# A change to a kernel

A Trainium2 kernel in Tile for eight cores. Each change is traced through the code before it is run; then its result is given, and at the end why.

## The inputs

From the reference program:

~~~python
kernel_name = 'mk_decoder_preln_d1_seqx_r4_1612eb'
~~~

The reference program's inputs, by name, type and shape, before any split over the cores:

~~~text
x: bfloat16 [16, 256, 512]
ctx_2048: bfloat16 [16, 256, 512]
L0_attn_Wq: bfloat16 [512, 512]
L0_attn_bq: bfloat16 [512]
L0_attn_Wk: bfloat16 [512, 512]
L0_attn_bk: bfloat16 [512]
L0_attn_Wv: bfloat16 [512, 512]
L0_attn_bv: bfloat16 [512]
L0_attn_Wo: bfloat16 [512, 512]
L0_attn_bo: bfloat16 [512]
L0_attn_slopes: bfloat16 [16]
L0_xattn_ssm_kernel: bfloat16 [32, 512]
L0_xattn_D: bfloat16 [32]
L0_ffn_router_gate: bfloat16 [8, 512]
L0_ffn_expert_gate_up: bfloat16 [8, 512, 512]
L0_ffn_expert_down: bfloat16 [8, 256, 512]
~~~

## The kernel

This version passes the check below. Lines that stand in the diff are not repeated here, as marked.

~~~python
import numpy as np
import ml_dtypes
import concourse.bass as bass
from concourse import mybir
from concourse.replica_groups import get_cc_xor_peer_info
BF = mybir.dt.bfloat16
F32 = mybir.dt.float32
ALU = mybir.AluOpType
ACT = mybir.ActivationFunctionType
GROUPS = [list(range(8))]
EPS = 1e-5
def input_shard_spec():
    c = ("core_a", "core_b", "hbm")
    return {"x": (c, None, None), "ctx_2048": (c, None, None)}
def view(ap, off, dims):
    return bass.AP(ap.tensor, ap.offset + off, [list(ap.ap[0])] + [list(d) for d in dims])
def kernel(tc, ins, outs):
    nc = tc.nc
# ... lines 19 to 59 stand in the diff
            eng.dma_start(out=t[:, 0:2048].rearrange("p (c e) -> p c e", c=4),
                          in_=ins["L0_attn_W" + nm][:, :].rearrange("(c p) e -> p c e", p=128))
# ... lines 62 to 98 stand in the diff
            rs = rot.tile([128, 1], F32, name="rs" + uid, tag="rs", bufs=4)
            nc.vector.bn_stats(out=st[:], in_=src)
            nc.vector.bn_aggr(out=mv[:], in_=st[:])
            nc.vector.tensor_scalar_add(out=mv[:, 1:2], in0=mv[:, 1:2], scalar1=EPS)
            nc.gpsimd.tensor_tensor(out=rs[:], in0=mv[:, 1:2], in1=mhalf[:], op=ALU.pow)
            nc.vector.tensor_scalar(out=dst, in0=src, scalar1=mv[:, 0:1], scalar2=rs[:],
                                    op0=ALU.subtract, op1=ALU.mult)
        cnt = [0]
        def copy(dst, src):
            cnt[0] += 1
            if cnt[0] % 2:
                nc.vector.tensor_copy(out=dst, in_=src)
# ... lines 111 to 288 stand in the diff
                layernorm(xb[:, t, :], q[:], f"b{t}")
                pst = transpose4([q[:, k * 128:(k + 1) * 128] for k in range(4)], "trq")
                to_ext(qx, pst, b, ib)
        def xattn(b):
            for half in range(2):
                t = b * 2 + half
                PR = [t4(f"PR{n}")[:, 0:2048].rearrange("p (t l h i) -> p t h l i", t=4, l=4, i=8) for n in range(2)]
                Yb = Y[:, half * 16:(half + 1) * 16, :, b, :]
                qb = qx[:, half * 16:(half + 1) * 16, :, b, :]
                for d in range(1, 5):
                    nc.vector.tensor_mul(out=PR[0][:, d - 1], in0=Yb[:, :, :, 8 * d:8 * d + 8], in1=qb[:, :, :, d:d + 8])
                nc.vector.tensor_mul(out=PR[1][:, 0], in0=Yb[:, :, :, 0:8], in1=qb[:, :, :, 0:8])
                for d in range(1, 4):
                    nc.vector.tensor_mul(out=PR[1][:, d, :, :, d:8], in0=Yb[:, :, :, 8 * d:8 * d + 8 - d],
# ... lines 303 to 309 stand in the diff
                        nc.tensor.matmul(ps[:, lb * 128:(lb + 1) * 128], lhsT=lt, rhs=ident,
                                         start=(k == 0), stop=(k == 7))
                nc.vector.tensor_add(out=xb[:, t, :], in0=ps[:], in1=xb[:, t, :])
# ... lines 313 to 322 stand in the diff
                m8 = rot.tile([128, 8], F32, name="m8", tag="m8", bufs=4)
                nc.vector.max(out=m8[:], in_=lg[:])
                dd = rot.tile([128, 4], F32, name="dd", tag="dd", bufs=4)
                nc.vector.tensor_sub(out=dd[:, 0:1], in0=m8[:, 0:1], in1=m8[:, 1:2])
                nc.scalar.activation(out=dd[:, 1:2], in_=dd[:, 0:1], func=ACT.Tanh, scale=0.5)
                nc.vector.tensor_scalar(out=dd[:, 2:3], in0=dd[:, 1:2], scalar1=-0.5, scalar2=0.5, op0=ALU.mult, op1=ALU.add)
                g1 = rot.tile([128, 8], F32, name="g1", tag="g1", bufs=4)
                g2 = rot.tile([128, 8], F32, name="g2", tag="g2", bufs=4)
                nc.vector.tensor_scalar(out=g1[:], in0=lg[:], scalar1=m8[:, 1:2], scalar2=dd[:, 2:3], op0=ALU.is_ge, op1=ALU.mult)
# ... lines 332 to 370 stand in the diff
                if r == 0:
                    cc.wait_entry_barrier(synchronizes=[])
                    n = 0
                    for k in range(1, 8):
                        n += bin(get_cc_xor_peer_info(arm.logical + k, k, node_id_4=arm.node_id_4).peer_dma_mask).count("1")
                    cc.wait_inc(cc.sems[b], n, acquire=[gat[b]])
                    for k in range(1, 8):
                        nc.sync.dma_start(out=out[2 * k + b, :, :].rearrange("(h p) e -> p h e", p=128),
                                          in_=gat[b, k].rearrange("p (t e) -> p t e", t=2))
                else:
                    peer = get_cc_xor_peer_info(arm.logical, r, node_id_4=arm.node_id_4)
                    cc.remote_dma(gat[b, r], o[:, 2 * b:2 * b + 2, :].rearrange("p t e -> p (t e)"),
                                  remote_sem=cc.sems[b], pid=peer.peer_pid,
# ... lines 384 to 396 stand in the diff
~~~

## The check

Each version is built for the chip and then run in the instruction-level simulator with its race detector on. The run must end, and the outputs must be finite and agree with the reference within bounds. A version can fail by a data race, a semaphore race, a deadlock, NaN or inf, wrong values, a read of memory that it has not written, or a refusal by the build. The simulator fills memory that was never written with NaN and refuses most reads of bytes that still belong to an earlier tile. Tile gives a tile its slot at its first write; tiles of one tag take their slots in the order in which the code first writes them, while other ready work may be reordered; a deadlock over slots is found when the kernel is built.

## Change 1, to the kernel above

~~~diff
--- before.py
+++ after.py
@@ -19,41 +19,37 @@
     out = outs[0]
     X = ins["x"][:, :, :].rearrange("b (h p) e -> p (b h) e", p=128)
     C = ins["ctx_2048"][:, :, :].rearrange("b (h p) e -> p (b h) e", p=128)
-    ident_np = np.eye(128, dtype=np.float32)
     j = np.arange(128)[:, None]
-    i = np.arange(256)[None, :]
-    A_np = np.concatenate([-np.abs(i - j), -np.abs(i - j - 128)], axis=1).astype(np.float32)
-    const_np = np.concatenate([ident_np, A_np], axis=1).astype(ml_dtypes.bfloat16)
+    x3 = np.arange(384)[None, :]
+    const_np = np.concatenate([np.eye(128), -np.abs(j - x3 + 128)], axis=1).astype(ml_dtypes.bfloat16)
     const_d = nc.inline_tensor(const_np, name="const_ia")
     sel_np = np.zeros((8, 8, 128), np.float32)
     for e in range(8):
         sel_np[e, e, :] = 1.0
-    selr_np = np.zeros((128, 4, 128), np.float32)
-    for r in range(4):
-        for f in range(4):
-            selr_np[32 * r + f, f, :] = 1.0
-    selr_d = nc.inline_tensor(selr_np.reshape(128, 512).astype(ml_dtypes.bfloat16), name="const_selr")
     sel_d = nc.inline_tensor(sel_np.reshape(8, 1024).astype(ml_dtypes.bfloat16), name="const_sel")
     kpad_d = nc.dram_tensor("kpad", [32, 640], BF)
     with tc.sbuf_pool(name="one", bufs=1) as one, \
-         tc.sbuf_pool(name="s4", bufs=11) as s4, \
+         tc.sbuf_pool(name="s4", bufs=10) as s4, \
          tc.sbuf_pool(name="rot", bufs=2) as rot, \
          tc.sbuf_pool(name="small", bufs=1) as small, \
          tc.tile_pool(name="dr", bufs=1, space=bass.MemoryType.DRAM) as dr, \
-         tc.psum_pool(name="pbig", bufs=2) as pbig, \
-         tc.psum_pool(name="pacc", bufs=2) as pacc, \
-         tc.psum_pool(name="pmm", bufs=2) as pmm:
+         tc.psum_pool(name="psc", bufs=3) as psc, \
+         tc.psum_pool(name="ptp", bufs=2) as ptp, \
+         tc.psum_pool(name="pac", bufs=3) as pac:
         def t4(name):
             return s4.tile([128, 2112], BF, name=name, tag="s4k")
-        def mmt(dt=F32, name="mm"):
-            return pmm.tile([128, 512], F32, name=name, tag="mm") if dt == F32 else pmm.tile([128, 512], BF, name=name, tag="mm")
+        def sc(name):
+            return psc.tile([128, 512], F32, name=name, tag="sc")
+        def acc(name):
+            return pac.tile([128, 512], F32, name=name, tag="acc")
+        def tp(name, dt=BF):
+            return ptp.tile([128, 512], dt, name=name, tag="tp")
         xt = one.tile([128, 4, 512], BF, name="xt")
-        for b in range(2):
-            nc.sync.dma_start(out=xt[:, 2 * b:2 * b + 2, :], in_=X[:, 2 * b:2 * b + 2, :])
-        cst = one.tile([128, 640], BF, name="cst")
+        nc.sync.dma_start(out=xt[:, 0:2, :], in_=X[:, 0:2, :])
+        cst = one.tile([128, 512], BF, name="cst")
         nc.scalar.dma_start(out=cst[:], in_=const_d[:, :])
         ident = cst[:, 0:128]
-        A = cst[:, 128:640]
+        A = cst[:, 128:512]
         wn = {}
         def load_w(nm, eng):
             t = t4("wn" + nm)
@@ -62,37 +58,36 @@
             wn[nm] = t[:, 0:2048].rearrange("p (c e) -> p c e", c=4)
         load_w("q", nc.scalar)
         load_w("k", nc.sync)
-        kp = small.tile([32, 640], BF, name="kp")
-        dcol = small.tile([32, 1], BF, name="dcol")
-        nc.gpsimd.memset(kp[:, 0:128], 0.0)
-        nc.sync.dma_start(out=kp[:, 128:640], in_=ins["L0_xattn_ssm_kernel"][:, :])
-        nc.sync.dma_start(out=dcol[:], in_=ins["L0_xattn_D"][:].rearrange("(p o) -> p o", o=1))
         brow = small.tile([8, 128], BF, name="brow")
         nc.scalar.dma_start(out=brow[0:4, :], in_=ins["L0_attn_bq"][:].rearrange("(c p) -> c p", p=128))
         nc.scalar.dma_start(out=brow[4:8, :], in_=ins["L0_attn_bk"][:].rearrange("(c p) -> c p", p=128))
         slp = small.tile([128, 16], BF, name="slp")
         nc.scalar.dma_start(out=slp[:], in_=ins["L0_attn_slopes"][:].partition_broadcast(128))
-        load_w("v", nc.scalar)
+        load_w("v", nc.sync)
+        bv = small.tile([128, 512], BF, name="bv")
+        nc.scalar.dma_start(out=bv[:], in_=ins["L0_attn_bv"][:].partition_broadcast(128))
+        nc.sync.dma_start(out=xt[:, 2:4, :], in_=X[:, 2:4, :])
+        kp = small.tile([32, 640], BF, name="kp")
+        dcol = small.tile([32, 1], BF, name="dcol")
+        nc.gpsimd.memset(kp[:, 0:128], 0.0)
+        nc.scalar.dma_start(out=kp[:, 128:640], in_=ins["L0_xattn_ssm_kernel"][:, :])
+        nc.scalar.dma_start(out=dcol[:], in_=ins["L0_xattn_D"][:].rearrange("(p o) -> p o", o=1))
         ct = rot.tile([128, 4, 512], BF, name="ct", tag="ct", bufs=1)
         nc.sync.dma_start(out=ct[:], in_=C)
-        bv = small.tile([128, 512], BF, name="bv")
-        nc.scalar.dma_start(out=bv[:], in_=ins["L0_attn_bv"][:].partition_broadcast(128))
+        rg = small.tile([8, 512], BF, name="rg")
+        nc.scalar.dma_start(out=rg[:], in_=ins["L0_ffn_router_gate"][:, :])
         bo = small.tile([128, 512], BF, name="bo")
         nc.scalar.dma_start(out=bo[:], in_=ins["L0_attn_bo"][:].partition_broadcast(128))
-        rg = small.tile([8, 512], BF, name="rg")
-        nc.scalar.dma_start(out=rg[:], in_=ins["L0_ffn_router_gate"][:, :])
         sel = small.tile([8, 8, 128], BF, name="sel")
         nc.scalar.dma_start(out=sel[:], in_=sel_d[:, :].rearrange("k (e m) -> k e m", e=8))
-        selr = small.tile([128, 4, 128], BF, name="selr")
-        nc.scalar.dma_start(out=selr[:], in_=selr_d[:, :].rearrange("k (e m) -> k e m", e=4))
         nc.vector.tensor_add(out=kp[:, 128:129], in0=kp[:, 128:129], in1=dcol[:])
         nc.sync.dma_start(out=kpad_d[:, :], in_=kp[:])
-        load_w("o", nc.scalar)
+        load_w("o", nc.sync)
         mhalf = small.tile([128, 1], F32, name="mhalf")
         nc.vector.memset(mhalf[:], -0.5)
-        SI = one.tile([128, 16, 128], BF, name="SI")
-        nc.gpsimd.tensor_mul(out=SI[:], in0=view(ident, 0, [[0, 16], [1, 128]]),
-                             in1=view(slp[:], 0, [[1, 16], [0, 128]]))
+        slf = small.tile([128, 16], F32, name="slf")
+        nc.vector.tensor_copy(out=slf[:], in_=slp[:])
+        BI = one.tile([128, 16, 384], F32, name="BI")
         def layernorm(src, dst, uid):
             st = rot.tile([128, 6], F32, name="st" + uid, tag="st", bufs=4)
             mv = rot.tile([128, 2], F32, name="mv" + uid, tag="mv", bufs=4)
@@ -111,178 +106,149 @@
             else:
                 nc.scalar.copy(out=dst, in_=src)
         def transpose4(srcs, name):
-            ps = mmt(BF, name)
+            ps = tp(name)
             for k in range(4):
                 nc.tensor.transpose(out=ps[:, k * 128:(k + 1) * 128], in_=srcs[k], identity=ident)
             return ps
         xT = t4("xT")[:, 0:2048].rearrange("p (c t) -> p c t", c=4)
-        for t in range(4):
-            xh = rot.tile([128, 512], BF, name="xh", tag="ln", bufs=3)
-            layernorm(xt[:, t, :], xh[:], f"a{t}")
-            ps = transpose4([xh[:, k * 128:(k + 1) * 128] for k in range(4)], "trx")
-            copy(xT[:, :, t * 128:(t + 1) * 128], ps[:].rearrange("p (c t) -> p c t", c=4))
         xb = one.tile([128, 4, 512], F32, name="xb")
-        for t in range(4):
-            nc.gpsimd.tensor_add(out=xb[:, t, :], in0=xt[:, t, :], in1=bo[:])
-        def make_wT(nm):
-            w = wn[nm]
-            wT = t4("wT" + nm)[:, 0:2048].rearrange("p (c t) -> p c t", c=4)
-            for eb in range(4):
-                ps = transpose4([w[:, fb, eb * 128:(eb + 1) * 128] for fb in range(4)], "trw")
-                copy(wT[:, eb, :], ps[:])
-            return wT
-        psb = pmm.tile([128, 512], BF, name="psb", tag="mm")
-        nc.tensor.transpose(out=psb[:, 0:8], in_=brow[:], identity=ident[0:8, 0:8])
-        for k in range(4):
-            nc.tensor.transpose(out=psb[:, 8 + 8 * k:16 + 8 * k], in_=rg[:, k * 128:(k + 1) * 128], identity=ident[0:8, 0:8])
-        bcol = small.tile([128, 8], F32, name="bcol")
-        nc.vector.tensor_copy(out=bcol[:], in_=psb[:, 0:8])
-        rT = small.tile([128, 4, 8], BF, name="rT")
-        nc.vector.tensor_copy(out=rT[:].rearrange("p a b -> p (a b)"), in_=psb[:, 8:40])
+        def ln1(b):
+            for t in range(2 * b, 2 * b + 2):
+                xh = rot.tile([128, 512], BF, name="xh", tag="ln", bufs=3)
+                layernorm(xt[:, t, :], xh[:], f"a{t}")
+                ps = transpose4([xh[:, k * 128:(k + 1) * 128] for k in range(4)], "trx")
+                copy(xT[:, :, t * 128:(t + 1) * 128], ps[:].rearrange("p (c t) -> p c t", c=4))
+        wT = {}
+        def make_wT(nm, fb):
+            if fb == 0:
+                wT[nm] = t4("wT" + nm)[:, 0:2048].rearrange("p (c t) -> p c t", c=4)
+            ps = transpose4([wn[nm][:, fb, eb * 128:(eb + 1) * 128] for eb in range(4)], "trw")
+            copy(wT[nm][:, :, fb * 128:(fb + 1) * 128], ps[:].rearrange("p (c t) -> p c t", c=4))
         SC = 32.0 ** -0.5
         QT = t4("QT")[:, 0:2048].rearrange("p (c t) -> p c t", c=4)
         KT = t4("KT")[:, 0:2048].rearrange("p (c t) -> p c t", c=4)
-        wqT = make_wT("q")
-        for fb in range(4):
-            ps = pacc.tile([128, 512], F32, name="psq", tag="acc")
-            for eb in range(4):
-                nc.tensor.matmul(ps[:], lhsT=wqT[:, eb, fb * 128:(fb + 1) * 128], rhs=xT[:, eb, :],
-                                 start=(eb == 0), stop=(eb == 3))
-            nc.vector.tensor_scalar(out=QT[:, fb, :], in0=ps[:], scalar1=bcol[:, fb:fb + 1], scalar2=SC,
-                                    op0=ALU.add, op1=ALU.mult)
-        wkT = make_wT("k")
-        for fb in range(4):
-            ps = pacc.tile([128, 512], F32, name="psk", tag="acc")
-            for eb in range(4):
-                nc.tensor.matmul(ps[:], lhsT=wkT[:, eb, fb * 128:(fb + 1) * 128], rhs=xT[:, eb, :],
-                                 start=(eb == 0), stop=(eb == 3))
-            nc.scalar.activation(out=KT[:, fb, :], in_=ps[:], func=ACT.Identity, bias=bcol[:, 4 + fb:5 + fb])
         V = t4("V")[:, 0:2112].rearrange("p (t h d) -> p t h d", t=4, h=16)
-        nc.gpsimd.memset(V[:, :, :, 32:33], 1.0)
-        wvT = make_wT("v")
-        for t in range(4):
-            ps = pacc.tile([128, 512], F32, name="psv", tag="acc")
-            for eb in range(4):
-                nc.tensor.matmul(ps[:], lhsT=xT[:, eb, t * 128:(t + 1) * 128], rhs=wvT[:, eb, :],
-                                 start=(eb == 0), stop=(eb == 3))
-            nc.vector.tensor_add(out=V[:, t, :, 0:32], in0=ps[:].rearrange("p (h d) -> p h d", h=16),
-                                 in1=bv[:].rearrange("p (h d) -> p h d", h=16))
+        bcol = small.tile([128, 8], F32, name="bcol")
+        rT = small.tile([128, 4, 8], BF, name="rT")
+        def qk(b, fb):
+            if b == 0:
+                make_wT("q", fb)
+                make_wT("k", fb)
+            ps = sc("psqk")
+            for k, nm in enumerate("qk"):
+                for eb in range(4):
+                    nc.tensor.matmul(ps[:, k * 256:(k + 1) * 256], lhsT=wT[nm][:, eb, fb * 128:(fb + 1) * 128],
+                                     rhs=xT[:, eb, b * 256:(b + 1) * 256], start=(eb == 0), stop=(eb == 3))
+            nc.vector.tensor_scalar(out=QT[:, fb, b * 256:(b + 1) * 256], in0=ps[:, 0:256], scalar1=bcol[:, fb:fb + 1],
+                                    scalar2=SC, op0=ALU.add, op1=ALU.mult)
+            nc.scalar.activation(out=KT[:, fb, b * 256:(b + 1) * 256], in_=ps[:, 256:512], func=ACT.Identity,
+                                 bias=bcol[:, 4 + fb:5 + fb])
+        def vproj(b):
+            for t in range(2 * b, 2 * b + 2):
+                ps = acc("psv")
+                for eb in range(4):
+                    nc.tensor.matmul(ps[:], lhsT=xT[:, eb, t * 128:(t + 1) * 128], rhs=wT["v"][:, eb, :],
+                                     start=(eb == 0), stop=(eb == 3))
+                nc.vector.tensor_add(out=V[:, t, :, 0:32], in0=ps[:].rearrange("p (h d) -> p h d", h=16),
+                                     in1=bv[:].rearrange("p (h d) -> p h d", h=16))
+        def bias_strip(h):
+            nc.vector.tensor_scalar(out=BI[:, h, :], in0=A, scalar1=slf[:, h:h + 1], scalar2=None, op0=ALU.mult)
         def to_ext(dst, ps, b, half):
             src = ps[:].rearrange("p (l h i) -> p l h i", l=4, h=16)
             d = dst[:, half * 16:(half + 1) * 16, :, b, :].rearrange("p h l i -> p l h i")
             copy(d[:, :, :, 0:8], src)
             nc.gpsimd.tensor_copy(out=d[:, :, :, 8:12], in_=d[:, :, :, 0:4])
         cx = one.tile([128, 32, 4, 2, 12], BF, name="cx")
-        for t in range(4):
-            cr = rot.tile([128, 512], BF, name="cr", tag="cr", bufs=2)
-            nc.gpsimd.tensor_copy(out=cr[:], in_=view(ct[:, t, :], 511, [[-1, 512]]))
-            ps = transpose4([cr[:, (3 - k) * 128:(4 - k) * 128] for k in range(4)], "trc")
-            to_ext(cx, ps, t // 2, t % 2)
         Y = one.tile([128, 32, 4, 2, 40], BF, name="Y")
-        NCH = 4
+        NCH = 8
         HC = 32 // NCH
-        for ch in range(NCH):
-            T = rot.tile([128, HC, 512], BF, name="T", tag="T", bufs=2)
-            nc.sync.dma_start(out=T[:], in_=bass.AP(kpad_d[:, :].tensor, ch * HC * 640 + 1,
-                                                    [[1, 128], [640, HC], [1, 512]]))
-            kv = rot.tile([128, HC, 4, 2, 40], BF, name="kv", tag="kv", bufs=2)
-            for mb in range(4):
-                for b in range(2):
-                    cs = cx[:, ch * HC:(ch + 1) * HC, mb, b, :]
-                    nc.vector.tensor_mul(
-                        out=kv[:, :, mb, b, :].rearrange("p h (d i) -> p h d i", d=5),
-                        in0=view(cs, 0, [[96, HC], [0, 5], [1, 8]]),
-                        in1=view(cs, 0, [[96, HC], [1, 5], [1, 8]]))
-            for hp in range(HC // 2):
-                ps = pbig.tile([128, 2, 512], F32, name="psy", tag="big")
-                for hh in range(2):
-                    h = hp * 2 + hh
-                    kvh = kv[:, h].rearrange("p m b c -> p (m b c)")
-                    for d in range(4):
-                        nc.tensor.matmul(ps[:, hh, d * 80:320], lhsT=T[:, h, d * 128:(d + 1) * 128],
-                                         rhs=kvh[:, 0:(4 - d) * 80], start=(d == 0), stop=(d == 3))
-                hg = ch * HC + hp * 2
-                nc.scalar.copy(out=Y[:, hg:hg + 2].rearrange("p h l b c -> p h (l b c)"), in_=ps[:, :, 0:320])
+        Ts = {}
+        def load_T(ch):
+            Ts[ch] = rot.tile([128, HC, 512], BF, name="T", tag="T", bufs=2)
+            nc.sync.dma_start(out=Ts[ch][:], in_=bass.AP(kpad_d[:, :].tensor, ch * HC * 640 + 1,
+                                                         [[1, 128], [640, HC], [1, 512]]))
+        def context():
+            for t in range(4):
+                cr = rot.tile([128, 512], BF, name="cr", tag="cr", bufs=2)
+                nc.gpsimd.tensor_copy(out=cr[:], in_=view(ct[:, t, :], 511, [[-1, 512]]))
+                ps = transpose4([cr[:, (3 - k) * 128:(4 - k) * 128] for k in range(4)], "trc")
+                to_ext(cx, ps, t // 2, t % 2)
+        def conv(ch):
+            T = Ts[ch]
+            for hh in range(HC):
+                h = ch * HC + hh
+                kv = rot.tile([128, 8, 5, 8], BF, name="kv", tag="kv", bufs=3)
+                eng = nc.vector if h % 3 == 0 else nc.gpsimd
+                ch_ = cx[:, h]
+                eng.tensor_mul(out=kv[:], in0=view(ch_, 0, [[12, 8], [0, 5], [1, 8]]),
+                               in1=view(ch_, 0, [[12, 8], [1, 5], [1, 8]]))
+                kvh = kv[:].rearrange("p m d i -> p (m d i)")
+                ps = acc("psy")
+                for d in range(4):
+                    nc.tensor.matmul(ps[:, d * 80:320], lhsT=T[:, hh, d * 128:(d + 1) * 128],
+                                     rhs=kvh[:, 0:(4 - d) * 80], start=(d == 0), stop=(d == 3))
+                nc.scalar.copy(out=Y[:, h].rearrange("p l b c -> p (l b c)"), in_=ps[:, 0:320])
         Wgu = one.tile([128, 8, 4, 512], BF, name="Wgu")
         Wd = one.tile([128, 8, 2, 512], BF, name="Wd")
-        for e in range(8):
-            nc.sync.dma_start(out=Wgu[:, e], in_=ins["L0_ffn_expert_gate_up"][e].rearrange("(c p) n -> p c n", p=128))
-            nc.sync.dma_start(out=Wd[:, e], in_=ins["L0_ffn_expert_down"][e].rearrange("(c p) n -> p c n", p=128))
-        woT = make_wT("o")
-        ctxT = t4("ctxT")[:, 0:2048].rearrange("p (c t) -> p c t", c=4)
+        def load_ffn():
+            for e in range(8):
+                nc.sync.dma_start(out=Wgu[:, e], in_=ins["L0_ffn_expert_gate_up"][e].rearrange("(c p) n -> p c n", p=128))
+                nc.sync.dma_start(out=Wd[:, e], in_=ins["L0_ffn_expert_down"][e].rearrange("(c p) n -> p c n", p=128))
         qx = one.tile([128, 32, 4, 2, 12], BF, name="qx")
-        hsT = t4("hsT")[:, 0:2048].rearrange("p (c t) -> p c t", c=4)
         w8 = small.tile([128, 4, 8], BF, name="w8")
         o = xt
         gat = dr.tile([2, 8, 128, 1024], BF, name="gat")
-        def scores(ps, L, R, b, half, hp, last):
-            for hh in range(2):
-                h = half * 8 + hp * 2 + hh
-                nc.tensor.matmul(ps[:, hh].rearrange("p a b -> p (a b)"), lhsT=SI[:, h, :], rhs=A,
-                                 start=True, stop=False, skip_group_check=True)
-            for blk in range(2):
-                for hh in range(2):
-                    h = half * 8 + hp * 2 + hh
-                    r, fb = (h % 4) * 32, h // 4
-                    nc.tensor.matmul(ps[:, hh, blk, :],
-                                     lhsT=L[r:r + 32, fb, b * 256 + blk * 128: b * 256 + (blk + 1) * 128],
-                                     rhs=R[r:r + 32, fb, b * 256:(b + 1) * 256],
-                                     start=False, stop=(last and blk == 1), skip_group_check=True)
-        def attention(b):
-            for half in range(2):
-                mz = rot.tile([128, 2, 128], BF, name="mz", tag="mz", bufs=2)
-                nc.gpsimd.memset(mz[:], 0.0)
-                for hp in range(4):
-                    ps = pbig.tile([128, 2, 2, 256], F32, name="psm", tag="big")
-                    scores(ps, QT, KT, b, half, hp, True)
-                    h0 = half * 8 + hp * 2
-                    nc.vector.tensor_reduce(out=view(mz[:], 32 * (h0 % 4) + h0 // 4, [[32, 2], [128, 2]]),
-                                            in_=ps[:], axis=mybir.AxisListType.X, op=ALU.max, negate=True)
-                pst = mmt(BF, "trm")
-                for ib in range(2):
-                    nc.tensor.transpose(out=pst[:, ib * 128:(ib + 1) * 128], in_=mz[:, ib, :], identity=ident)
-                mT = rot.tile([128, 256], BF, name="mT", tag="mT", bufs=2)
-                nc.vector.tensor_copy(out=mT[:], in_=pst[:, 0:256])
-                O = [pacc.tile([128, 512], F32, name=f"O{ib}", tag="acc") for ib in range(2)]
-                for hp in range(4):
-                    ps = pbig.tile([128, 2, 2, 256], F32, name="pss", tag="big")
-                    scores(ps, KT, QT, b, half, hp, False)
-                    for hh in range(2):
-                        h = half * 8 + hp * 2 + hh
-                        r, fb = (h % 4) * 32, h // 4
-                        nc.tensor.matmul(ps[:, hh].rearrange("p a b -> p (a b)"), lhsT=selr[r:r + 32, fb, :],
-                                         rhs=view(mT[r:r + 32, :], 0, [[0, 2], [1, 256]]),
-                                         start=False, stop=True, skip_group_check=True)
-                    P = rot.tile([128, 2, 2, 256], BF, name="P", tag="P", bufs=2)
-                    nc.scalar.activation(out=P[:], in_=ps[:], func=ACT.Exp)
-                    for hh in range(2):
-                        h = half * 8 + hp * 2 + hh
-                        hl = hp * 2 + hh
-                        for ib in range(2):
-                            for jb in range(2):
-                                nc.tensor.matmul(O[ib][:, hl * 33:(hl + 1) * 33],
-                                                 lhsT=P[:, hh, jb, ib * 128:(ib + 1) * 128],
-                                                 rhs=V[:, b * 2 + jb, h, :],
-                                                 start=(jb == 0), stop=(jb == 1))
-                for ib in range(2):
-                    t = b * 2 + ib
-                    o3 = O[ib][:, 0:264].rearrange("p (h d) -> p h d", h=8)
-                    rec = rot.tile([128, 8], F32, name="rec", tag="rec", bufs=4)
-                    nc.vector.reciprocal(out=rec[:], in_=o3[:, :, 32])
-                    cth = rot.tile([128, 256], BF, name="cth", tag="cth", bufs=3)
-                    nc.vector.tensor_mul(out=cth[:].rearrange("p (h d) -> p h d", h=8), in0=o3[:, :, 0:32],
-                                         in1=view(rec[:], 0, [[1, 8], [0, 32]]))
-                    pst = mmt(BF, "trctx")
-                    for k in range(2):
-                        nc.tensor.transpose(out=pst[:, k * 128:(k + 1) * 128], in_=cth[:, k * 128:(k + 1) * 128], identity=ident)
-                    copy(ctxT[:, half * 2:half * 2 + 2, t * 128:(t + 1) * 128],
-                         pst[:, 0:256].rearrange("p (c t) -> p c t", c=2))
+        late = {}
+        def late_tiles():
+            late["ctxT"] = t4("ctxT")[:, 0:2048].rearrange("p (c t) -> p c t", c=4)
+            late["hsT"] = t4("hsT")[:, 0:2048].rearrange("p (c t) -> p c t", c=4)
+        def attn_head(b, g, k, O):
+            h = g * 4 + k
+            r = k * 32
+            ps = sc("pss")
+            S = rot.tile([128, 2, 256], F32, name="S", tag="S", bufs=3)
+            P = rot.tile([128, 2, 256], BF, name="P", tag="P", bufs=3)
+            mn = rot.tile([128, 2], F32, name="mn", tag="mn", bufs=6)
+            for ib in range(2):
+                nc.tensor.matmul(ps[:, ib * 256:(ib + 1) * 256],
+                                 lhsT=QT[r:r + 32, g, b * 256 + ib * 128: b * 256 + (ib + 1) * 128],
+                                 rhs=KT[r:r + 32, g, b * 256:(b + 1) * 256], start=True, stop=True)
+            for ib in range(2):
+                nc.vector.tensor_tensor_reduce(out=S[:, ib, :], in0=ps[:, ib * 256:(ib + 1) * 256],
+                                               in1=BI[:, h, 128 - 128 * ib:384 - 128 * ib], scale=-1.0, scalar=3.0e38,
+                                               op0=ALU.add, op1=ALU.min, accum_out=mn[:, ib:ib + 1])
+                nc.scalar.activation(out=P[:, ib, :], in_=S[:, ib, :], func=ACT.Exp, scale=-1.0, bias=mn[:, ib:ib + 1])
+            pt = tp("ptr")
+            for ib in range(2):
+                for jb in range(2):
+                    nc.tensor.transpose(out=pt[:, (ib * 2 + jb) * 128:(ib * 2 + jb + 1) * 128],
+                                        in_=P[:, ib, jb * 128:(jb + 1) * 128], identity=ident)
+            PT = rot.tile([128, 4, 128], BF, name="PT", tag="PT", bufs=3)
+            copy(PT[:].rearrange("p a b -> p (a b)"), pt[:])
+            for ib in range(2):
+                for jb in range(2):
+                    nc.tensor.matmul(O[:, (ib * 4 + k) * 33:(ib * 4 + k + 1) * 33], lhsT=PT[:, ib * 2 + jb, :],
+                                     rhs=V[:, b * 2 + jb, h, :], start=(jb == 0), stop=(jb == 1))
+        def attn_group(b, g):
+            O = acc("O")
+            for k in range(4):
+                attn_head(b, g, k, O)
+            o3 = O[:, 0:264].rearrange("p (h d) -> p h d", h=8)
+            rec = rot.tile([128, 8], F32, name="rec", tag="rec", bufs=4)
+            nc.vector.reciprocal(out=rec[:], in_=o3[:, :, 32])
+            cth = rot.tile([128, 256], BF, name="cth", tag="cth", bufs=3)
+            nc.vector.tensor_mul(out=cth[:].rearrange("p (h d) -> p h d", h=8), in0=o3[:, :, 0:32],
+                                 in1=view(rec[:], 0, [[1, 8], [0, 32]]))
+            pst = tp("trctx")
+            for ib in range(2):
+                nc.tensor.transpose(out=pst[:, ib * 128:(ib + 1) * 128], in_=cth[:, ib * 128:(ib + 1) * 128], identity=ident)
+            copy(late["ctxT"][:, g, b * 256:(b + 1) * 256], pst[:, 0:256])
         def post_attn(b):
             for ib in range(2):
                 t = b * 2 + ib
-                ps = pacc.tile([128, 512], F32, name="pso", tag="acc")
+                ps = acc("pso")
                 for eb in range(4):
-                    nc.tensor.matmul(ps[:], lhsT=ctxT[:, eb, t * 128:(t + 1) * 128], rhs=woT[:, eb, :],
+                    nc.tensor.matmul(ps[:], lhsT=late["ctxT"][:, eb, t * 128:(t + 1) * 128], rhs=wT["o"][:, eb, :],
                                      start=(eb == 0), stop=(eb == 3))
                 nc.vector.tensor_add(out=xb[:, t, :], in0=ps[:], in1=xb[:, t, :])
                 q = rot.tile([128, 512], BF, name="q", tag="ln", bufs=3)
@@ -303,7 +269,7 @@
                                          in1=qb[:, :, :, 0:8 - d])
                     nc.vector.tensor_mul(out=PR[1][:, d, :, :, 0:d], in0=Yb[:, :, :, 8 * d + 8 - d:8 * d + 8],
                                          in1=qb[:, :, :, 8 - d:8])
-                ps = pacc.tile([128, 512], F32, name="psx", tag="acc")
+                ps = acc("psx")
                 for lb in range(4):
                     for k in range(8):
                         lt = PR[k // 4][:, k % 4, :, lb, :].rearrange("p h i -> p (h i)")
@@ -313,10 +279,10 @@
                 hs = rot.tile([128, 512], BF, name="hs", tag="ln", bufs=3)
                 layernorm(xb[:, t, :], hs[:], f"c{t}")
                 pst = transpose4([hs[:, k * 128:(k + 1) * 128] for k in range(4)], "trh")
-                copy(hsT[:, :, t * 128:(t + 1) * 128], pst[:].rearrange("p (c t) -> p c t", c=4))
-                psl = mmt(F32, "psl")
+                copy(late["hsT"][:, :, t * 128:(t + 1) * 128], pst[:].rearrange("p (c t) -> p c t", c=4))
+                psl = tp("psl", F32)
                 for fb in range(4):
-                    nc.tensor.matmul(psl[:, 0:8], lhsT=hsT[:, fb, t * 128:(t + 1) * 128], rhs=rT[:, fb, :],
+                    nc.tensor.matmul(psl[:, 0:8], lhsT=late["hsT"][:, fb, t * 128:(t + 1) * 128], rhs=rT[:, fb, :],
                                      start=(fb == 0), stop=(fb == 3))
                 lg = rot.tile([128, 8], F32, name="lg", tag="lg", bufs=4)
                 nc.vector.tensor_copy(out=lg[:], in_=psl[:, 0:8])
@@ -332,39 +298,42 @@
                 nc.vector.tensor_scalar(out=g2[:], in0=lg[:], scalar1=m8[:, 0:1], scalar2=dd[:, 1:2], op0=ALU.is_ge, op1=ALU.mult)
                 nc.vector.tensor_add(out=w8[:, t, :], in0=g1[:], in1=g2[:])
         def moe(b):
-            psw = mmt(BF, "psw")
+            psw = tp("psw")
             for tt in range(2):
                 nc.tensor.transpose(out=psw[0:8, tt * 128:(tt + 1) * 128], in_=w8[:, 2 * b + tt, :], identity=ident)
-            wT = rot.tile([8, 256], BF, name="wT8", tag="wT8", bufs=2)
-            nc.vector.tensor_copy(out=wT[:], in_=psw[0:8, 0:256])
+            wT8 = rot.tile([8, 256], BF, name="wT8", tag="wT8", bufs=2)
+            nc.vector.tensor_copy(out=wT8[:], in_=psw[0:8, 0:256])
             wb = t4("wb")[:, 0:2048].rearrange("p (e t) -> p e t", e=8)
             for e2 in range(4):
-                ps = mmt(F32, "psb")
+                ps = tp("psb", F32)
                 for k in range(2):
-                    nc.tensor.matmul(ps[:, k * 256:(k + 1) * 256], lhsT=sel[:, 2 * e2 + k, :], rhs=wT[:], start=True, stop=True)
-                nc.scalar.copy(out=wb[:, 2 * e2:2 * e2 + 2, :], in_=ps[:].rearrange("p (e t) -> p e t", e=2))
-            acc = [pacc.tile([128, 512], F32, name=f"acc{tt}", tag="acc") for tt in range(2)]
+                    nc.tensor.matmul(ps[:, k * 256:(k + 1) * 256], lhsT=sel[:, 2 * e2 + k, :], rhs=wT8[:], start=True, stop=True)
+                nc.scalar.mul(out=wb[:, 2 * e2:2 * e2 + 2, :], in_=ps[:].rearrange("p (e t) -> p e t", e=2), mul=0.5)
+            ac = [acc(f"acc{tt}") for tt in range(2)]
             for e in range(8):
-                ps = pbig.tile([128, 2, 2, 256], F32, name="psg", tag="big")
-                for gu in range(2):
-                    for blk in range(2):
+                for blk in range(2):
+                    ps = sc("psg")
+                    for gu in range(2):
                         for fb in range(4):
-                            nc.tensor.matmul(ps[:, gu, blk, :],
+                            nc.tensor.matmul(ps[:, gu * 256:(gu + 1) * 256],
                                              lhsT=Wgu[:, e, fb, blk * 256 + gu: blk * 256 + 256: 2],
-                                             rhs=hsT[:, fb, b * 256:(b + 1) * 256],
+                                             rhs=late["hsT"][:, fb, b * 256:(b + 1) * 256],
                                              start=(fb == 0), stop=(fb == 3))
-                sg = rot.tile([128, 2, 256], BF, name="sg", tag="sg", bufs=2)
-                nc.scalar.activation(out=sg[:], in_=ps[:, 0], func=ACT.Silu)
-                nc.vector.tensor_mul(out=sg[:], in0=sg[:], in1=view(wb[:, e, :], 0, [[0, 2], [1, 256]]))
-                h = rot.tile([128, 2, 256], BF, name="h", tag="h", bufs=2)
-                nc.vector.tensor_mul(out=h[:], in0=ps[:, 1], in1=sg[:])
-                for tt in range(2):
-                    for blk in range(2):
-                        nc.tensor.matmul(acc[tt][:], lhsT=h[:, blk, tt * 128:(tt + 1) * 128], rhs=Wd[:, e, blk, :],
+                    th = rot.tile([128, 256], F32, name="th", tag="th", bufs=3)
+                    nc.scalar.activation(out=th[:], in_=ps[:, 0:256], func=ACT.Tanh, scale=0.5)
+                    sg = rot.tile([128, 256], BF, name="sg", tag="sg", bufs=3)
+                    nc.vector.scalar_tensor_tensor(out=sg[:], in0=th[:], scalar=1.0, in1=ps[:, 0:256],
+                                                   op0=ALU.add, op1=ALU.mult)
+                    sw = rot.tile([128, 256], BF, name="sw", tag="sw", bufs=3)
+                    nc.gpsimd.tensor_mul(out=sw[:], in0=sg[:], in1=wb[:, e, :])
+                    h = rot.tile([128, 256], BF, name="h", tag="h", bufs=3)
+                    nc.vector.tensor_mul(out=h[:], in0=ps[:, 256:512], in1=sw[:])
+                    for tt in range(2):
+                        nc.tensor.matmul(ac[tt][:], lhsT=h[:, tt * 128:(tt + 1) * 128], rhs=Wd[:, e, blk, :],
                                          start=(e == 0 and blk == 0), stop=(e == 7 and blk == 1))
             for tt in range(2):
                 t = 2 * b + tt
-                nc.vector.tensor_add(out=o[:, t, :], in0=acc[tt][:], in1=xb[:, t, :])
+                nc.vector.tensor_add(out=o[:, t, :], in0=ac[tt][:], in1=xb[:, t, :])
         def send_out(cc, b):
             for arm in tc.SwitchCoreId([mybir.EngineType.Pool, mybir.EngineType.SP]):
                 r = arm.logical % 8
@@ -384,13 +353,50 @@
                                   routing_id=peer.peer_routing_id, dma_engine_mask=peer.peer_dma_mask)
             nc.scalar.dma_start(out=out[b, :, :].rearrange("(h p) e -> p h e", p=128), in_=o[:, 2 * b:2 * b + 2, :])
         with tc.collective(replica_groups=GROUPS, shared_outs=[gat[:]], sems=2) as cc:
-            attention(0)
+            ln1(0)
+            psb = tp("psb0")
+            nc.tensor.transpose(out=psb[:, 0:8], in_=brow[:], identity=ident[0:8, 0:8])
+            for k in range(4):
+                nc.tensor.transpose(out=psb[:, 8 + 8 * k:16 + 8 * k], in_=rg[:, k * 128:(k + 1) * 128], identity=ident[0:8, 0:8])
+            nc.vector.tensor_copy(out=bcol[:], in_=psb[:, 0:8])
+            nc.vector.tensor_copy(out=rT[:].rearrange("p a b -> p (a b)"), in_=psb[:, 8:40])
+            nc.gpsimd.memset(V[:, :, :, 32:33], 1.0)
+            qk(0, 0)
+            for h in range(4):
+                bias_strip(h)
+            for fb in range(4):
+                make_wT("v", fb)
+            vproj(0)
+            late_tiles()
+            for g in range(4):
+                if g:
+                    qk(0, g)
+                    for h in range(4):
+                        bias_strip(4 * g + h)
+                attn_group(0, g)
+            for ch in range(2):
+                load_T(ch)
+            load_ffn()
+            ln1(1)
+            for t in range(4):
+                nc.gpsimd.tensor_add(out=xb[:, t, :], in0=xt[:, t, :], in1=bo[:])
+            for fb in range(4):
+                make_wT("o", fb)
+            context()
             post_attn(0)
+            for ch in range(NCH):
+                if ch >= 2:
+                    load_T(ch)
+                conv(ch)
+            for fb in range(4):
+                qk(1, fb)
+            vproj(1)
             xattn(0)
-            attention(1)
+            for g in range(4):
+                attn_group(1, g)
             post_attn(1)
-            xattn(1)
             moe(0)
             send_out(cc, 0)
+            xattn(1)
             moe(1)
             send_out(cc, 1)
~~~

### Trace

1. Hunks in order.
 - Constants: `const_np` becomes identity plus a 384-wide strip, `cst` is 512 wide, `selr` goes.
 - Pools: `s4` 11 to 10 buffers; PSUM becomes `psc` 3, `ptp` 2, `pac` 3.
 - Loads: reordered over the sync and scalar queues; `slf` and `BI` replace `SI`.
 - Projection: `make_wT` works per `fb`, `qk` per batch and `fb`, `vproj` per batch.
 - Convolution: eight chunks, `kv` per head, part on GpSimd.
 - Attention: scores, `tensor_tensor_reduce`, Exp, transpose of P, product with V.
 - xattn: new PSUM names, `late["hsT"]`.
 - moe: Tanh form of Silu, weights halved.
 - Main: all phases now run inside `tc.collective` in a new order.

2. Strip indices. Column x of `A` holds -|j - x + 128|. For ib=0 the slice is 128:384, so x = 128+i and the value is -|j-i|. For ib=1 it is 0:256, x = i, value -|j+128-i|. Row j of block ib is query 128·ib + j, so both agree with the bias, and 384 columns suffice. `A = cst[:, 128:512]` is 384 wide.

3. PSUM banks. Each [128,512] F32 tile is 2 KiB, and a BF tile is padded to a bank. 3+2+3 = 8, the whole of PSUM. It fits.

4. SBUF total, since `BI` alone is 24576 bytes.
 - `one`: xt 4096, cst 1024, BI 24576, xb 8192, cx 6144, Y 20480, Wgu 32768, Wd 16384, qx 6144: 119808.
 - `s4`: 10 × 4224 = 42240, running 162048.
 - `rot`, large tags: ln 3072, ct 4096, cr 2048, T 8192, kv 1920, S 6144, P 3072, PT 3072, cth 1536, th 3072, sg, sw and h 1536 each, wT8 1024: 41856, running 203904.
 - `small`, rounded to 32 bytes: 6976, running 210880.
 - Small `rot` tags at 32 bytes a slot: st, mv, rs, rec, lg, m8, dd, g1, g2 at 128 each and mn 192: 1344.
 The total is 212224. The Trainium skill's SBUF page gives about 208 KiB usable, 212992 bytes. About 768 bytes remain. It fits on that figure, narrowly, and the figure is approximate. An eleventh `s4` slot would not have fitted.

5. With `s4` one slot shorter and phases reordered, does the tag `s4k` still turn over? List its tiles by first write in the code.
 - 1 `wnq`, 2 `wnk`, 3 `wnv`, 4 `wno`: all four `load_w` DMAs stand before the body.
 - 5 `xT`: `copy(xT[:, :, t * 128:...` in `ln1(0)`.
 - 6 `V`: `nc.gpsimd.memset(V[:, :, :, 32:33], 1.0)`.
 - 7 `wTq`, 8 `wTk`: in `qk(0, 0)`.
 - 9 `QT`, 10 `KT`: the two evacuations in `qk(0, 0)`.
 - 11 `wTv`: the copy in `make_wT("v", 0)`.
 Ten slots are taken when the eleventh tile asks.

6. Which of the ten can be released before `wTv` is written?
 - `wnq` and `wnk` are read one `fb` at a time; the last reads are `make_wT("q", 3)` and `make_wT("k", 3)` in `qk(0, 3)`, after the v block in the code.
 - `wnv` is read until `make_wT("v", 3)`, part of the same block.
 - `wno` is read by `make_wT("o", fb)`, after all of attention(0).
 - `xT`, `wTq`, `wTk`, `QT`, `KT` and `V` are read up to batch 1.
 So no release comes from earlier code. The only way out is for later ready work, such as `qk(0, 1)` to `qk(0, 3)`, to be moved ahead of the stalled copy.

7. Can that work move ahead? `qk(0, 1)` starts with `make_wT("q", 1)`, whose `transpose4` writes a tile of tag `tp` with two slots. The order of first writes in that tag is: four transposes... of `trx`, correction: `ln1(0)` has t=0 and 1, hence two `trx`, then `psb0`, q0, k0, v0, v1, v2, v3, then the `qk(0, 1)` tiles.
 - v0: the PE transposes read `wnv` and fill one `tp` slot; its `copy` into `wTv` needs an `s4k` slot and stops.
 - v1: the second `tp` slot fills; its copy writes the same `wTv` and stops.
 - v2: needs a `tp` slot; v0 and v1 still hold both.
 - q1 stands after v2 and v3 in the tag, so it cannot take a slot first, and both slots are held anyway.

8. The cycle therefore is: `wTv` waits for the release of `wnq` (one candidate, like `wnk`); `wnq` is released after the transposes of `make_wT("q", 3)`; these need a `tp` slot behind v0 to v3; v0's `tp` tile is released by the copy into `wTv`. Could another candidate break it? `wnv` needs v2 and v3 transposed, blocked by the same two slots. `wno` needs `tp` tiles later still. `xT` needs `qk(1, 3)` and `vproj(1)`, the latter reading `wTv`. `V` waits for `vproj`, which reads `wTv`. Nothing breaks it. No choice of engine or queue order helps, because the two tag orders are fixed.

9. Would a later first write jump the queue in `s4k`? The next is `ctxT` in `attn_group(0, 0)`, behind `wTv` in the tag and in need of a slot itself. It offers no way out.

10. Remaining places, briefly.
 - `kv` view: `cx[:, h]` has m stride 24 and b stride 12, so `[12, 8]` walks (m, b) rightly; 40 elements each gives 80 per m, matching `d * 80`.
 - GpSimd operands: `cx`, `sg`, `wb` and `mhalf` are all SBUF, so the PSUM ban is respected.
 - `tensor_tensor_reduce` reads one PSUM and one SBUF tensor; one PSUM input is legal. Its scale -1 with min makes `mn` the negated maximum, and Exp of -S + `mn` is the shifted softmax.
 - Groups in `O` share a bank. Each pair jb=0,1 ends before the next opens; the PSUM page says `first_mm` clears bits, not data, so finished columns survive.
 - Tanh form: 0.5·x·(1+tanh(x/2)) is Silu, the 0.5 sitting in `wb`.
 - `late["ctxT"]` is set by `late_tiles()` before `attn_group(0, 0)`.

11. Weighing. The slot cycle in steps 5 to 8 holds on every schedule and is met while the kernel is being built. The SBUF margin in step 4 is thin, and a refusal for space is the lesser possibility. No value fault was found. The forecast is a deadlock over slots, with `wTv` waiting for `s4k` while the `tp` slots hold its own sources.

Verdict before the run: it deadlocks (chance of passing: 5 in 100).

### Result

The version deadlocked.

~~~text
concourse.bass_interp.DeadlockException: Deadlock detected!
Tile cr_831 (needed by I-832, InstTensorCopy from kernel.py::173) is waiting for a slot of tag 'cr' (without tag= or offset=, a tile's tag is its name) of pool 'rot' (bufs=2); all of that tag's slots are held by cr_813, cr_822.
Tile trw_255 (needed by I-256, InstMatmult from kernel.py::111) is waiting for a slot of tag 'tp' of pool 'ptp' (bufs=2); all of that tag's slots are held by trw_243, trw_249.
Tile wTv_242 (needed by I-254, InstTensorCopy from kernel.py::107) is waiting for a slot of tag 's4k' of pool 's4' (bufs=10); all of that tag's slots are held by KT_160, QT_159, V_161, wTk_220, wTq_213, wnk_123, wno_150, wnq_121, wnv_130, xT_157.
Tile P_347 (needed by I-352, InstActivation from kernel.py::220) is waiting for a slot of tag 'P' (without tag= or offset=, a tile's tag is its name) of pool 'rot' (bufs=3); all of that tag's slots are held by P_284, P_305, P_326.
Tile T_957 (needed by I-958, InstDMACopy from kernel.py::168) is waiting for a slot of tag 'T' (without tag= or offset=, a tile's tag is its name) of pool 'rot' (bufs=2); all of that tag's slots are held by T_734, T_736.
If the tiles on a line above must be live at the same time, raise bufs= for their tag or give some of them another tag.
Core 0, ins I-257, InstMatmult from kernel.py::111 deadlocked waiting for instruction I-256, InstMatmult from kernel.py::111 to start in instruction I-257
Core 0, ins I-258, InstMatmult from kernel.py::111 deadlocked waiting for instruction I-256, InstMatmult from kernel.py::111 to start in instruction I-258
Core 0, ins I-260, InstTensorCopy from kernel.py::105 deadlocked waiting for instruction I-259, InstMatmult from kernel.py::111 to complete in instruction I-260
Core 0, ins I-260, InstTensorCopy from kernel.py::105 deadlocked waiting for instruction I-256, InstMatmult from kernel.py::111 to complete in instruction I-260
[cut]
~~~

## Trying a fix

Steps 5 to 8 found it. wTv_242 needs an `s4k` slot, all ten held; trw_243 and trw_249 hold both `tp` slots, so trw_255 waits. wnq_121 and wnk_123 are freed only by transposes behind them, which must come before `make_wT("v", 0)`.

~~~diff
--- before.py
+++ after.py
@@ -132,7 +132,8 @@
         rT = small.tile([128, 4, 8], BF, name="rT")
         def qk(b, fb):
-            if b == 0:
-                make_wT("q", fb)
-                make_wT("k", fb)
+            if b == 0 and fb == 0:
+                for f in range(4):
+                    make_wT("q", f)
+                    make_wT("k", f)
             ps = sc("psqk")
             for k, nm in enumerate("qk"):
~~~

All of `wnq` and `wnk` is now read before the v block, so `wTv` takes one slot and `ctxT` the other. `wTo` follows `wnv`, the first `PR` tile follows `wno`, and `wTq`, `wTk`, `xT` and `wTv` end before the rest need slots. No space is added; step 4's margin of 768 bytes stays. The remaining risk is a value fault or race that the deadlock hid. Chance of passing: 83 in 100.

The patched version passed the check.

The run confirms that the early transposes let the build finish, and the check found no second fault; it was not on a chip. The patch cures the fault for the check. It gives up interleaving the later `q` and `k` weight transposes with attention of batch 0; the projections stay interleaved. "Must come before" is too strong: delaying `load_w("o", nc.sync)` would also leave `wTv` a slot.

## Why change 1 failed

The rule, from the message and Tile's slot order, is that a tag's tiles take slots in the order of their first writes. A release helps only if it can be reached without the tile that waits for it. The kernel before the change also loaded `wno` early, but it had `bufs=11`, and each whole `make_wT` for q and k ended the reads of its source before the v block.

On a chip. The build stops while the instructions are being ordered, so no program exists and nothing reaches a chip.

The trace in hindsight. Steps 5 to 8 decided it: their ten holders are exactly the ten in the message, and the two stuck `tp` tiles are v0 and v1. Step 7 first wrote "four transposes" and corrected itself to two `trx` tiles, but its order of the `tp` tag is still false at one place. After v3 come the four `ptr` tiles and the `trctx` tile of `attn_group(0, 0)`, since the loop calls `qk(0, g)` only for g above 0; the tiles of `qk(0, 1)` follow those. This puts `qk(0, 1)` further back in the tag and leaves the verdict as it was.

The byte sum in step 4 recounts to 212224, leaving 768 of 212992, though that limit is an approximate figure. The failing version did not settle the values. The patched version has the same pools, strip, attention and mixture code, and it passed, so the space sufficed and the values agreed in the check.

To carry over. When a change splits a staged transform into pieces, moves a tag's first writes or last reads, or cuts its `bufs`, list that tag's tiles by first write with each one's last reader, then check that the readers which free a slot can still get their own tags' slots, here the two of `tp`.
